# Macaron transformer block: ternary gated feed-forwards around rotary grouped-query attention

A Trainium2 kernel in raw Bass, and a series of changes to it. Each change is traced through the code, then its result is given.

The kernel first quantizes the weights to ternary values, then runs a gated feed-forward, the QKV projections with rotary embedding, attention, the output projection and a further feed-forward stage, with intermediates such as `x1`, `qk_parts`, `att` and `x2` held in DRAM. Each phase is a `nc.Block` in which every engine runs its own stream, and explicit semaphores counted over the whole phase order them. `steps` unrolls software pipelines: a stage with lag `l` handles item `k - l` in step `k`, and the stages of one step are issued in list order. In `attention` the tensor engine makes the products for the row maxima, the scores and the weighted sums, the vector engine reduces the maxima, the scalar engine takes exponentials and copies `out_ps` to `out`, and the sync engine stores `out` to `att` and `den`. In `attention_output` two slots of `a`, `dn` and `x` rotate between sync loads, vector normalising, matmuls and residual adds.

## The inputs

The reference program's inputs, by name, type and shape:

~~~text
L0_attn_x: float32 [4, 1024, 512]
L0_attn_Wq: float32 [512, 512]
L0_attn_bq: float32 [512]
L0_attn_Wk: float32 [128, 512]
L0_attn_bk: float32 [128]
L0_attn_Wv: float32 [128, 512]
L0_attn_bv: float32 [128]
L0_attn_Wo: float32 [512, 512]
L0_attn_bo: float32 [512]
L0_ffn_w_gate_up: float32 [4096, 512]
L0_ffn_w_proj: float32 [512, 2048]
~~~

## The kernel

This version passes the check below. Parts that the changes do not touch are left out, as marked.

~~~python
from contextlib import ExitStack
import numpy as np
import concourse.bass as bass
from concourse import mybir
F32 = mybir.dt.float32
BF16 = mybir.dt.bfloat16
F16 = mybir.dt.float16
ALU = mybir.AluOpType
ACT = mybir.ActivationFunctionType
AX = mybir.AxisListType
P = 128
B, T, D = 4, 1024, 512
NT = B * T
HID = 4 * D
QG = 64
HQ, HKV = 32, 8
HD = D // HQ
GH = HQ // HKV
FQ, FK = HQ * HD, HKV * HD
FA = FQ + FK
FALL = FA + FK
TT = 512
NTILE = NT // TT
SUB = TT // P
DC = D // P
HC = HID // P
NU = 2 * HC + DC * DC
LN_EPS = 1e-5
RMS_EPS = float(np.finfo(np.float32).eps)
def after(eng, semaphore, value):
    if not (isinstance(value, int) and value <= 0):
        eng.wait_ge(semaphore, value)
def steps(eng, n, stages, unroll=2, peel=4):
    last = n + max(lag for lag, _ in stages)
    peel += (n - peel) % unroll
    def step(k, base, static):
        for lag, stage in stages:
            if static and not 0 <= k - lag < n:
                continue
            stage(k - lag, (base - lag) % unroll)
    for k in range(min(peel, n)):
        step(k, k, True)
    if n > peel:
        with eng.Fori(0, (n - peel) // unroll) as i:
            for r in range(unroll):
                step(i * unroll + (peel + r), peel + r, False)
    for k in range(max(peel, n), last):
        step(k, k, True)
def ternary_weights(nc, units, ident16, wt):
    G = D // QG
    with ExitStack() as ctx:
        def sb(name, shape, dt):
            return ctx.enter_context(nc.sbuf_tensor("tw_" + name, shape, dt))
        def sem(name):
            return ctx.enter_context(nc.semaphore("tw_" + name))
# ... lines 56 to 67 left out
        turned = [ctx.enter_context(nc.psum_tensor(f"tw_turned{k}", [P, 2 * DC, P], BF16)) for k in range(2)]
# ... lines 69 to 81 left out
        def grouped(ap):
            return ap.rearrange("p (g n) -> p g n", g=G)
        def spread(ap):
            return ap.unsqueeze(2).broadcast_to([P, G, QG])
        block = ctx.enter_context(nc.Block())
        @block.sync
        def _(sp):
            def load(u, k):
                after(sp, casts, u - 1)
                sp.dma_start(raw[:, k, :], units[u]).then_inc(raw_in[k], 16)
            steps(sp, NU, [(0, load)])
        @block.scalar
        def _(act):
            def parts(u, k):
                act.wait_ge(raw_in[k], (u - k) // 2 * 16 + 16)
                after(act, signeds, u - 1)
                nc.scalar.copy(w16[:, k, :], raw[:, k, :]).then_inc(casts, 1)
                act.wait_ge(casts, u + 1)
                nc.scalar.activation(mag[:, k, :], w16[:, k, :], ACT.Abs)
                nc.scalar.activation(sgn[:, k, :], w16[:, k, :], ACT.Sign).then_inc(mags, 1)
            def store(u, k):
                act.wait_ge(turns, u + 1)
                nc.scalar.copy(wt[:, u], turned[k][:, 0:DC, :]).then_inc(stores, 1)
            steps(act, NU, [(0, parts), (2, store)])
        @block.vector
        def _(dve):
            def scaling(u, k):
                dve.wait_ge(mags, u + 1)
                nc.vector.tensor_reduce(total[:, k, :], grouped(mag[:, k, :]), AX.X, ALU.add).then_inc(totals, 1)
                dve.wait_ge(totals, u + 1)
                after(dve, levels, u - 1)
                nc.vector.tensor_scalar(scale[:, k, :], total[:, k, :], 1.0 / QG, 1e-8, ALU.mult,
                                        ALU.max).then_inc(scales, 1)
                dve.wait_ge(scales, u + 1)
                nc.vector.tensor_scalar(limit[:, k, :], scale[:, k, :], 0.5 + 2.0 ** -9, None,
                                        ALU.mult).then_inc(limits, 1)
                dve.wait_ge(limits, u + 1)
                nc.vector.tensor_tensor(grouped(keep[:, k, :]), grouped(mag[:, k, :]), spread(limit[:, k, :]),
                                        ALU.is_gt).then_inc(keeps, 1)
            def rounding(u, k):
                dve.wait_ge(levels, u + 1)
                nc.vector.tensor_tensor(change[:, k, :], level[:, k, :], mag[:, k, :],
                                        ALU.subtract).then_inc(changes, 1)
                dve.wait_ge(changes, u + 1)
                nc.vector.tensor_tensor(quant[:, k, :], mag[:, k, :], change[:, k, :],
                                        ALU.add).then_inc(quants, 1)
            steps(dve, NU, [(0, scaling), (1, rounding)])
        @block.gpsimd
        def _(pool):
            def levelling(u, k):
                pool.wait_ge(keeps, u + 1)
                nc.gpsimd.tensor_tensor(grouped(level[:, k, :]), grouped(keep[:, k, :]), spread(scale[:, k, :]),
                                        ALU.mult).then_inc(levels, 1)
            def signing(u, k):
                pool.wait_ge(quants, u + 1)
                after(pool, turns, u - 1)
                nc.gpsimd.tensor_tensor(signed[:, k, :], quant[:, k, :], sgn[:, k, :],
                                        ALU.mult).then_inc(signeds, 1)
            steps(pool, NU, [(0, levelling), (1, signing)])
        @block.tensor
        def _(pe):
            def turn(u, k):
                pe.wait_ge(signeds, u + 1)
                after(pe, stores, u - 1)
                for c in range(DC):
                    last = nc.tensor.transpose(turned[k][:, c, :], signed[:, k, c * P:(c + 1) * P], ident16)
                last.then_inc(turns, 1)
            steps(pe, NU, [(0, turn)])
def ffn(nc, name, src, dst, wt, ident, ones, neg_half):
    src_t = src.rearrange("(t s p) d -> t p s d", s=SUB, p=P)
    dst_t = dst.rearrange("(t s p) d -> t p s d", s=SUB, p=P)
    with ExitStack() as ctx:
        def sb(n, shape, dt):
            return ctx.enter_context(nc.sbuf_tensor(f"{name}_{n}", shape, dt))
        def bank(n):
            return ctx.enter_context(nc.psum_tensor(f"{name}_{n}", [P, TT], F32))
        def sem(n):
            return ctx.enter_context(nc.semaphore(f"{name}_{n}"))
# ... lines 160 to 209 left out
        def _(sp):
            sp.dma_start(x[:], src_t[0]).then_inc(x_in, 16)
            sp.dma_start(y[:], src_t[0]).then_inc(y_in, 16)
            def load_x(t, _):
                sp.wait_ge(turned, t * DC)
                sp.dma_start(x[:], src_t[t]).then_inc(x_in, 16)
            def store_y(t, _):
                sp.wait_ge(ys, t * SUB + SUB)
                sp.dma_start(dst_t[t], y[:]).then_inc(stored, 16)
                sp.wait_ge(stored, t * 16 + 16)
            def load_y(t, _):
                sp.dma_start(y[:], src_t[t]).then_inc(y_in, 16)
            load_x(1, 0)
            with sp.Fori(1, NTILE - 1) as t:
                load_x(t + 1, 0)
                store_y(t - 1, 0)
                load_y(t, 0)
            store_y(NTILE - 2, 0)
            load_y(NTILE - 1, 0)
            store_y(NTILE - 1, 0)
        @block.vector
        def _(dve):
            def row_stats(t):
                dve.wait_ge(x_in, t * 16 + 16)
                for s in range(SUB):
                    nc.vector.bn_stats(stats[:, s, :], x[:, s, :]).then_inc(stat, 1)
            def row_moments(t):
                for s in range(SUB):
                    nc.vector.bn_aggr(mv[:, s, :], stats[:, s, :]).then_inc(aggr, 1)
                dve.wait_ge(aggr, t * SUB + SUB)
                nc.vector.tensor_scalar(var_eps[:], mv[:, :, 1], LN_EPS, None, ALU.add).then_inc(veps, 1)
# ... lines 241 to 246 left out
            def low_parts(t):
                for c in range(DC):
                    dve.wait_ge(his, t * DC + (c + 1))
                    nc.vector.tensor_tensor(xt_lo[:, c, :], turn_ps[c % 2][:], xt_hi[:, c, :],
                                            ALU.subtract).then_inc(los, 1)
            def hidden(t, c):
                if not (isinstance(t, int) and t == 0):
                    dve.wait_ge(hlos, t * HC + (c + 1 - HC))
                dve.wait_ge(silus, t * HC + (c + 1))
                nc.vector.tensor_tensor(h[:, c, :], gate[:, c % 2, :], up_ps[c % 2][:],
                                        ALU.mult).then_inc(hs, 1)
            def inverse_rms(t):
                dve.wait_ge(mss, t + 1)
# ... lines 260 to 265 left out
            def normalise_hidden(t):
                dve.wait_ge(spreads, t + 1)
                for c in range(HC):
                    nc.vector.tensor_tensor(h[:, c, :], h[:, c, :], inv_ps[:], ALU.mult).then_inc(hns, 1)
            def residual(t):
                dve.wait_ge(y_in, t * 16 + 16)
                dve.wait_ge(outs, t * HC + HC)
                for s in range(SUB):
                    nc.vector.scalar_tensor_tensor(out=y[:, s, :], in0=out_ps[s][:], scalar=0.5, in1=y[:, s, :],
                                                   op0=ALU.mult, op1=ALU.add).then_inc(ys, 1)
            def gate_up(t, next_rows):
                for c in range(HC):
                    if next_rows and c == 5:
                        dve.wait_ge(stat, t * SUB + 2 * SUB)
                    hidden(t, c)
                    if next_rows and c == 4:
# ... lines 282 to 286 left out
            row_stats(0)
            dve.wait_ge(stat, SUB)
            row_moments(0)
            normalise_rows(0)
# ... lines 291 to 306 left out
        @block.scalar
        def _(act):
            def high_parts(t):
                for c in range(DC):
                    act.wait_ge(turned, t * DC + (c + 1))
                    nc.scalar.copy(xt_hi[:, c, :], turn_ps[c % 2][:]).then_inc(his, 1)
            def gate_up(t):
                first = isinstance(t, int) and t == 0
                for c in range(HC + 1):
                    if c < HC:
                        act.wait_ge(gu, t * HC + (c + 1))
                        if c >= 2 or not first:
                            act.wait_ge(hs, t * HC + (c - 1))
                        nc.scalar.activation(gate[:, c % 2, :], gate_ps[c % 2][:], ACT.Silu).then_inc(silus, 1)
                    if c >= 1:
                        act.wait_ge(hs, t * HC + c)
                        if c >= 3 or not first:
                            act.wait_ge(accs, t * (HC - 1) + max(c - 3, 1 if c == 3 else 0))
                        nc.scalar.square(sq[:, (c - 1) % 2, :], h[:, c - 1, :]).then_inc(sqs, 1)
            def split_hidden(t):
                first = isinstance(t, int) and t == 0
                for c in range(HC):
                    act.wait_ge(hns, t * HC + (c + 1))
                    if not first:
                        act.wait_ge(outs, t * HC + (c + 1 - HC))
                    nc.scalar.copy(h_hi[:, c, :], h[:, c, :]).then_inc(hhis, 1)
            high_parts(0)
            gate_up(0)
            high_parts(1)
            split_hidden(0)
            with act.Fori(1, NTILE - 1) as t:
                gate_up(t)
                high_parts(t + 1)
                split_hidden(t)
            gate_up(NTILE - 1)
            split_hidden(NTILE - 1)
        @block.gpsimd
        def _(pool):
            def inverse_root(out, in_, done):
                nc.gpsimd.tensor_tensor(out, in_, neg_half, ALU.pow).then_inc(done, 1)
            def gate_up(t, next_rows):
                for c in range(1, HC):
                    pool.wait_ge(sqs, t * HC + (c + 1))
                    if c == 1:
                        after(pool, mss, t)
                        nc.gpsimd.tensor_tensor(sqsum[:], sq[:, 0, :], sq[:, 1, :], ALU.add).then_inc(accs, 1)
                    else:
                        pool.wait_ge(accs, t * (HC - 1) + (c - 1))
                        nc.gpsimd.tensor_tensor(sqsum[:], sqsum[:], sq[:, c % 2, :], ALU.add).then_inc(accs, 1)
                    if next_rows and c == 5:
                        pool.wait_ge(veps, t + 2)
                        inverse_root(rstd[:], var_eps[:], rstds)
                pool.wait_ge(mean, t + 1)
                inverse_root(inv[:], ms[:], invs)
                for c in range(HC):
                    pool.wait_ge(hhis, t * HC + (c + 1))
                    nc.gpsimd.tensor_tensor(h_lo[:, c, :], h[:, c, :], h_hi[:, c, :],
                                            ALU.subtract).then_inc(hlos, 1)
            pool.wait_ge(veps, 1)
            inverse_root(rstd[:], var_eps[:], rstds)
            gate_up(0, True)
            with pool.Fori(1, NTILE - 1) as t:
                gate_up(t, True)
            gate_up(NTILE - 1, False)
        @block.tensor
        def _(pe):
# ... lines 373 to 444 left out
            between(NTILE - 1, True, False)
            pe.wait_ge(hlos, NTILE * HC)
            pe.wait_ge(ys, (NTILE - 1) * SUB)
            for c in range(HC):
                project(NTILE - 1, c)
NSUB = NT // P
NF = FA // P
def projections(nc, x1, rope_rows, w_qkv, bias, qk_parts, v_rows, ident, neg_half):
    x_s = x1.rearrange("(i p) d -> i p d", p=P)
    v_s = v_rows.rearrange("(i p) f -> i p f", p=P)
    rope_s = rope_rows.rearrange("(i p) f -> i p f", p=P)
    with ExitStack() as ctx:
        def sb(n, shape, dt):
            return ctx.enter_context(nc.sbuf_tensor(f"pj_{n}", shape, dt))
        def bank(n, shape):
            return ctx.enter_context(nc.psum_tensor(f"pj_{n}", shape, F32))
        def sem(n):
            return ctx.enter_context(nc.semaphore(f"pj_{n}"))
        x = sb("x", [P, 2, D], F32)
        rope = sb("rope", [P, 4, 2 * HD], F32)
        stats = sb("stats", [P, 2, 6], F32)
        mv = sb("mv", [P, 2, 2], F32)
        var_eps = sb("var_eps", [P, 2], F32)
        rstd = sb("rstd", [P, 2], F32)
        xt = sb("xt", [P, 2, DC, P], F32)
        rows = sb("rows", [P, 2, FALL], F32)
        cosd = sb("cosd", [P, 2, FA], F32)
        sind = sb("sind", [P, 2, FA], F32)
        high = sb("high", [P, 2, NF, 2 * P], BF16)
# ... lines 474 to 499 left out
        block = ctx.enter_context(nc.Block())
        def heads(ap):
            return ap.rearrange("p (h d) -> p h d", d=HD)
        def per_head(ap, n):
            return ap.unsqueeze(1).broadcast_to([P, FA // HD, n])
        @block.sync
        def _(sp):
            def load(i, k):
                after(sp, turned, i - 1)
                sp.dma_start(x[:, k % 2, :], x_s[i]).then_inc(x_in[k % 2], 16)
                sp.dma_start(rope[:, k, :], rope_s[i]).then_inc(x_in[k % 2], 16)
            def store_v(i, k):
                sp.wait_ge(biased, i + 1)
                sp.dma_start(v_s[i], rows[:, k, FA:FALL]).then_inc(v_out[k], 16)
            def store_parts(i, k):
                if k % 2 == 0:
                    return
                pair = k // 2
                sp.wait_ge(lows, i + 1)
                per_batch = T // (2 * P)
                b = (i // 2) // per_batch
                t0 = ((i // 2) % per_batch) * (2 * P)
                for n, part in enumerate((high, mid, low)):
                    out = qk_parts[b].rearrange("(c p) n t -> n p c t", p=P)[n][:, :, bass.ds(t0, 2 * P)]
                    sp.dma_start(out, part[:, pair]).then_inc(parts_out[pair], 16)
            steps(sp, NSUB, [(0, load), (2, lambda i, k: store_v(i, k % 2)),
                             (4, store_parts)], unroll=4, peel=8)
            for k in range(2):
                sp.wait_ge(v_out[k], NSUB // 2 * 16)
                sp.wait_ge(parts_out[k], NSUB // 4 * 48)
        @block.vector
        def _(dve):
            def row_stats(i, k):
                k %= 2
                dve.wait_ge(x_in[k], (i - k) // 2 * 32 + 32)
                nc.vector.bn_stats(stats[:, k, :], x[:, k, :]).then_inc(stat, 1)
            def row_moments(i, k):
                k %= 2
                nc.vector.bn_aggr(mv[:, k, :], stats[:, k, :]).then_inc(aggr, 1)
                dve.wait_ge(aggr, i + 1)
                nc.vector.tensor_scalar(var_eps[:, k:k + 1], mv[:, k, 1:2], LN_EPS, None, ALU.add).then_inc(veps, 1)
            def normalise(i, k):
                k %= 2
                dve.wait_ge(rstds, i + 1)
                nc.vector.tensor_scalar(x[:, k, :], x[:, k, :], mv[:, k, 0:1], rstd[:, k:k + 1],
                                        ALU.subtract, ALU.mult).then_inc(normed, 1)
            def add_bias(i, k):
                k %= 2
                after(dve, feats, i - 1)
                if isinstance(i, int):
                    if i >= 2:
                        dve.wait_ge(v_out[k], (i - k) // 2 * 16)
                else:
                    dve.wait_ge(v_out[k], (i - k) // 2 * 16)
                dve.wait_ge(prods, i + 1)
                nc.vector.tensor_tensor(rows[:, k, :], row_ps[k][:, 0:FALL], bias, ALU.add).then_inc(biased, 1)
            def cosine(i, slot):
                k = slot % 2
                dve.wait_ge(biased, i + 1)
                nc.vector.tensor_tensor(heads(cosd[:, k, :]), heads(rows[:, k, 0:FA]),
                                        per_head(rope[:, slot, 0:HD], HD), ALU.mult).then_inc(cosines, 1)
            def rotate(i, k):
                k %= 2
                dve.wait_ge(cosines, i + 1)
                dve.wait_ge(sines, i + 1)
                nc.vector.tensor_tensor(cosd[:, k, :], cosd[:, k, :], sind[:, k, :], ALU.add).then_inc(roped, 1)
            def remainder(i, k):
                dve.wait_ge(highs, i + 1)
                after(dve, lows, i - 1)
                nc.vector.tensor_tensor(rest[:, k % 2], feat_ps[:, 0:NF, :],
                                        high[:, k // 2, :, (k % 2) * P:(k % 2 + 1) * P],
                                        ALU.subtract).then_inc(rests, 1)
            def stats_made(i, _):
                dve.wait_ge(stat, i + 1)
            steps(dve, NSUB, [(0, row_stats), (0, stats_made), (4, remainder), (0, row_moments),
                              (1, normalise), (2, add_bias), (2, cosine), (2, rotate)], unroll=4, peel=8)
        @block.gpsimd
        def _(pool):
            def root(i, k):
                k %= 2
                pool.wait_ge(veps, i + 1)
                nc.gpsimd.tensor_tensor(rstd[:, k:k + 1], var_eps[:, k:k + 1], neg_half[:, 0:1],
                                        ALU.pow).then_inc(rstds, 1)
            def sine(i, slot):
                k = slot % 2
                half = HD // 2
                pool.wait_ge(biased, i + 1)
                after(pool, roped, i - 1)
                for to, of in ((0, half), (half, 0)):
                    last = nc.gpsimd.tensor_tensor(
                        heads(sind[:, k, :])[:, :, to:to + half], heads(rows[:, k, 0:FA])[:, :, of:of + half],
                        per_head(rope[:, slot, HD + to:HD + to + half], half), ALU.mult)
                last.then_inc(sines, 1)
            def low_part(i, k):
                pool.wait_ge(mids, i + 1)
                cols = slice((k % 2) * P, (k % 2 + 1) * P)
                nc.gpsimd.tensor_tensor(low[:, k // 2, :, cols], rest[:, k % 2], mid[:, k // 2, :, cols],
                                        ALU.subtract).then_inc(lows, 1)
            steps(pool, NSUB, [(0, root), (2, sine), (4, low_part)], unroll=4, peel=8)
        @block.scalar
        def _(act):
            def copy_turned(i, k):
                act.wait_ge(turned, i + 1)
                after(act, prods, i - 1)
                nc.scalar.copy(xt[:, k % 2], turn_ps[k % 2][:]).then_inc(copied, 1)
            def high_part(i, k):
                act.wait_ge(feats, i + 1)
                if not isinstance(i, int):
                    act.wait_ge(parts_out[k // 2], (i - k) // 4 * 48)
                elif i >= 4:
                    act.wait_ge(parts_out[k // 2], i // 4 * 48)
                nc.scalar.copy(high[:, k // 2, :, (k % 2) * P:(k % 2 + 1) * P], feat_ps[:, 0:NF, :]).then_inc(highs, 1)
            def mid_part(i, k):
                act.wait_ge(rests, i + 1)
                nc.scalar.copy(mid[:, k // 2, :, (k % 2) * P:(k % 2 + 1) * P], rest[:, k % 2]).then_inc(mids, 1)
            steps(act, NSUB, [(4, high_part), (2, copy_turned), (4, mid_part)], unroll=4, peel=8)
        @block.tensor
        def _(pe):
            def turn(i, k):
                k %= 2
                pe.wait_ge(normed, i + 1)
                after(pe, copied, i - 1)
                for c in range(DC):
                    last = nc.tensor.transpose(turn_ps[k][:, c, :], x[:, k, c * P:(c + 1) * P], ident)
                last.then_inc(turned, 1)
            def product(i, k):
                k %= 2
                pe.wait_ge(copied, i + 1)
                after(pe, biased, i - 1)
                for c0, c1 in ((0, FQ), (FQ, FALL)):
                    for c in range(DC):
                        last = nc.tensor.matmul(row_ps[k][:, c0:c1], xt[:, k, c, :], w_qkv[:, c, c0:c1],
                                                start=(c == 0), stop=(c == DC - 1))
                last.then_inc(prods, 1)
            def features(i, k):
                k %= 2
                pe.wait_ge(roped, i + 1)
                after(pe, rests, i)
                for c in range(NF):
                    last = nc.tensor.transpose(feat_ps[:, c, :], cosd[:, k, c * P:(c + 1) * P], ident)
                last.then_inc(feats, 1)
            steps(pe, NSUB, [(1, turn), (2, product), (3, features)], unroll=4, peel=8)
TERMS = ((0, 0), (0, 1), (1, 0), (1, 1), (0, 2), (2, 0))
SROWS = len(TERMS) * HD
KROWS = SROWS + 2
QB = 512
NB = T // QB
KC = T // P
NG = B * HKV
MU = GH * QB // P
MSTEP = MU // KC
SU = KC * GH
RING = 3
PBUF = 4
TURN_AT = 2
TURN_POS = TURN_AT * GH
Q_DMAS = K_DMAS = len(TERMS)
MAX_DMAS = 2 * GH
def attention(nc, qk_parts, v_rows, att, den, ident):
    with ExitStack() as ctx:
        def sb(n, shape, dt):
            return ctx.enter_context(nc.sbuf_tensor(f"at_{n}", shape, dt))
        def bank(n, width):
            return ctx.enter_context(nc.psum_tensor(f"at_{n}", [P, width], F32))
        def sem(n):
            return ctx.enter_context(nc.semaphore(f"at_{n}"))
# ... lines 666 to 690 left out
        out_copied = sem("out_copied")
        out_stored = [sem(f"out_stored{h}") for h in range(NB)]
        block = ctx.enter_context(nc.Block())
        def groups(eng, run):
            with eng.Fori(0, NG // 2 - 1) as i:
                for k in range(2):
                    run(i * 2 + k, k, i, 2)
            run(NG - 2, 0, NG // 2 - 1, 1)
            run(NG - 1, 1, NG // 2 - 1, 0)
        @block.sync
        def _(sp):
            def load_q(G, k, h):
                b, g = G // HKV, G % HKV
                for s, (part, _) in enumerate(TERMS):
                    src = qk_parts[b][bass.ds(g * (GH * HD), GH * HD), part, h * QB:(h + 1) * QB]
                    sp.dma_start(q[k][s * HD:(s + 1) * HD, :, h * QB:(h + 1) * QB],
                                 src.rearrange("(j d) t -> d j t", d=HD)).then_inc(q_in[k][h], 16)
            def load_k(G, dst, done):
                b, g = G // HKV, G % HKV
                for s, (_, part) in enumerate(TERMS):
                    sp.dma_start(dst[s * HD:(s + 1) * HD, :],
                                 qk_parts[b][bass.ds(g * HD + FQ, HD), part, :]).then_inc(done, 16)
            def load_v(G, k):
                b, g = G // HKV, G % HKV
                src = v_rows.rearrange("(b c p) f -> b p c f", c=KC, p=P)[b][:, :, bass.ds(g * HD, HD)]
                sp.dma_start(v[k][:, :, 0:HD], src).then_inc(v_in[k], 16)
            def store_max(n, k, h):
                sp.wait_ge(m_split, n + 1)
                for r in range(2):
                    for j in range(GH):
                        sp.dma_start(q[k][SROWS + r:SROWS + r + 1, j, h * QB:(h + 1) * QB],
                                     max_parts[j * (MU // GH):(j + 1) * (MU // GH), h, r, :]).then_inc(max_in[k][h], 16)
            def store_out(G, h):
                sp.wait_ge(out_copied, G * NB + (h + 1))
                cols = slice(h * QB, (h + 1) * QB)
                for j in range(GH):
                    r0 = 2 * HD * j
                    sp.dma_start(att[G][j * HD:(j + 1) * HD, cols], out[r0:r0 + HD, h, :]).then_inc(out_stored[h], 16)
                    sp.dma_start(den[G][j:j + 1, cols],
                                 out[r0 + HD:r0 + HD + 1, h, :]).then_inc(out_stored[h], 16)
            for G in range(2):
                load_k(G, km[G], km_in[G])
                for h in range(NB):
                    load_q(G, G, h)
            for G in range(2):
                load_k(G, ks[G], ks_in[G])
                load_v(G, G)
            store_max(0, 0, 0)
            def run(G, k, before, follow):
                if follow >= 2:
                    sp.wait_ge(m_done, (G + 1) * (NB * MU))
                    load_k(G + 2, km[k], km_in[k])
                for h in range(NB):
                    if h == 0:
                        store_max(G * NB + 1, k, 1)
                    elif follow >= 1:
                        store_max(G * NB + 2, 1 - k, 0)
                    if follow >= 2:
                        sp.wait_ge(s_done, (G * NB + (h + 1)) * SU)
                        load_q(G + 2, k, h)
                        if h == NB - 1:
                            load_k(G + 2, ks[k], ks_in[k])
                    store_out(G, h)
                if follow >= 2:
                    load_v(G + 2, k)
            groups(sp, run)
            for h in range(NB):
                sp.wait_ge(out_stored[h], NG * GH * 32)
        @block.tensor
        def _(pe):
            pe.sem_inc(pv_done, PBUF)
            def maxima(m, k, h, u):
                j, c = u // (QB // P), u % (QB // P)
                after(pe, maxed, m * MU + (u - 1))
                for half in range(T // QB):
                    last = nc.tensor.matmul(max_ps[u % 2][:, half * QB:(half + 1) * QB],
                                            q[k][0:SROWS, j, h * QB + c * P:h * QB + (c + 1) * P],
                                            km[k][:, half * QB:(half + 1) * QB], start=True, stop=True)
                last.then_inc(m_done, 1)
            def turn_maxima(m, h, ps):
                pe.wait_ge(maxed, m * MU + MU)
                nc.tensor.transpose(ps[0:MU, 0:P], neg_max[:, h, :], ident).then_inc(m_turned, 1)
# ... lines 773 to 782 left out
            def weigh(n, k, kc):
                pe.wait_ge(exps, n * SU + ((kc + 1) * GH + RING))
                for j in range(GH):
                    last = nc.tensor.matmul(out_ps[2 * HD * j:2 * HD * (j + 1), :], v[k][:, kc, :],
                                            probs[:, kc % PBUF, j, :], start=(kc == 0), stop=(kc == KC - 1),
                                            tile_position=(0, 2 * HD * j))
                last.then_inc(pv_done, 1)
# ... lines 790 to 794 left out
            turn_maxima(0, 0, score_ps[0])
            pe.wait_ge(ones_set, 4)
            def run(G, k, before, follow):
                for h in range(NB):
                    n = G * NB + h
                    if h == 0:
                        pe.wait_ge(ks_in[k], before * (16 * K_DMAS) + 16 * K_DMAS)
                        pe.wait_ge(v_in[k], before * 16 + 16)
                        if follow >= 1:
                            pe.wait_ge(km_in[1 - k], (before + k) * (16 * K_DMAS) + 16 * K_DMAS)
                    pe.wait_ge(max_in[k][h], before * (16 * MAX_DMAS) + 16 * MAX_DMAS)
                    if follow >= 1:
                        pe.wait_ge(q_in[1 - k][h], (before + k) * (16 * Q_DMAS) + 16 * Q_DMAS)
                    turned = h == 0 or follow >= 1
                    for kc in range(KC):
                        if kc == TURN_AT and turned:
                            pe.wait_ge(exps, n * SU + (TURN_POS - RING + 1 + RING))
                            turn_maxima(n + 1, 1 - h, score_ps[TURN_POS % RING])
                        ahead = [lambda u=u: maxima(n + NB, 1 - k, h, u)
                                 for u in range(kc * MSTEP, (kc + 1) * MSTEP)] if follow >= 1 else []
                        for j in range(GH):
                            scores(n, k, h, kc, j, turned)
                            if kc < KC - 1 and j % 2 == 1 and ahead:
                                ahead.pop(0)()
                        if kc >= 1:
                            if kc == 1:
                                pe.wait_ge(out_copied, n)
                            weigh(n, k, kc - 1)
                        for unit in ahead:
                            unit()
                    weigh(n, k, KC - 1)
            groups(pe, run)
        @block.scalar
        def _(act):
            act.sem_inc(exps, RING)
            def run(G, k, before, follow):
                for h in range(NB):
                    n = G * NB + h
                    for kc in range(KC):
                        act.wait_ge(pv_done, n * KC + (kc + 1))
                        for j in range(GH):
                            unit = kc * GH + j
                            pos = unit + (unit >= TURN_POS)
                            act.wait_ge(s_done, n * SU + (unit + 1))
                            nc.scalar.activation(probs[:, kc % PBUF, j, :], score_ps[pos % RING][:], ACT.Exp,
                                                 scale=HD ** -0.5).then_inc(exps, 1)
                    act.wait_ge(out_stored[h], G * (GH * 32))
                    act.wait_ge(pv_done, n * KC + (KC + PBUF))
                    nc.scalar.copy(out[:, h, :], out_ps[:]).then_inc(out_copied, 1)
            groups(act, run)
        @block.vector
        def _(dve):
            def maxima(m, h, u):
                dve.wait_ge(m_done, m * MU + (u + 1))
                nc.vector.tensor_reduce(neg_max[:, h, u:u + 1], max_ps[u % 2][:], AX.X, ALU.max,
                                        negate=True).then_inc(maxed, 1)
            def split_maxima(m, h, ps):
                dve.wait_ge(m_turned, m + 1)
                nc.vector.tensor_copy(max_parts[:, h, 0, :], ps[0:MU, 0:P]).then_inc(m_high, 1)
                dve.wait_ge(m_high, m + 1)
                nc.vector.tensor_tensor(max_parts[:, h, 1, :], ps[0:MU, 0:P], max_parts[:, h, 0, :],
                                        ALU.subtract).then_inc(m_split, 1)
            for k in range(2):
                nc.vector.memset(ks[k][SROWS:KROWS, :], 1.0).then_inc(ones_set, 1)
                nc.vector.memset(v[k][:, :, HD:2 * HD], 1.0).then_inc(ones_set, 1)
            for m in range(NB):
                for u in range(MU):
                    maxima(m, m, u)
            split_maxima(0, 0, score_ps[0])
            def run(G, k, before, follow):
                for h in range(NB):
                    n = G * NB + h
                    for u in range(MU):
                        if u == TURN_AT * MSTEP and (h == 0 or follow >= 1):
                            split_maxima(n + 1, 1 - h, score_ps[TURN_POS % RING])
                        if follow >= 1:
                            maxima(n + NB, h, u)
            groups(dve, run)
def attention_output(nc, x1, att, den, w_o, bias, x2):
    x1_t = x1.rearrange("(t s p) d -> t p s d", s=SUB, p=P)
    x2_t = x2.rearrange("(t s p) d -> t p s d", s=SUB, p=P)
    GC = P // (GH * HD)
    PER = T // TT
    att_b = att.rearrange("(b c g) f t -> b (g f) c t", b=B, g=GC)
    den_b = den.rearrange("(b c g) j t -> b c (g j) t", b=B, g=GC)
    with ExitStack() as ctx:
        def sb(n, shape, dt):
            return ctx.enter_context(nc.sbuf_tensor(f"ao_{n}", shape, dt))
        def sem(n):
            return ctx.enter_context(nc.semaphore(f"ao_{n}"))
# ... lines 885 to 887 left out
        ps = [[ctx.enter_context(nc.psum_tensor(f"ao_ps{k}{s}", [P, D], F32)) for s in range(SUB)] for k in range(2)]
# ... lines 889 to 892 left out
        biased = sem("biased")
        prods = sem("prods")
        sums = sem("sums")
        stored = [sem(f"stored{k}") for k in range(2)]
        A_DMAS = 1 + DC * (P // HD)
        block = ctx.enter_context(nc.Block())
        @block.sync
        def _(sp):
            def load(t, k):
                after(sp, prods, (t - 1) * SUB)
                b = t // PER
                cols = bass.ds((t % PER) * TT, TT) if not isinstance(t, int) else slice(t % PER * TT, (t % PER + 1) * TT)
                for c in range(DC):
                    sp.dma_start(a[:, k, c, :], att_b[b][:, c, cols]).then_inc(a_in[k], 16)
                    sp.dma_start(dn[:, k, c, :],
                                 den_b[b][c][:, cols].unsqueeze(1).broadcast_to([P // HD, HD, TT])).then_inc(a_in[k], 16)
                if not isinstance(t, int):
                    sp.wait_ge(stored[k], (t - k) // 2 * 16)
                elif t >= 2:
                    sp.wait_ge(stored[k], t // 2 * 16)
                sp.dma_start(x[:, k], x1_t[t]).then_inc(x_in[k], 16)
            def store(t, k):
                sp.wait_ge(sums, t * SUB + SUB)
                sp.dma_start(x2_t[t], x[:, k]).then_inc(stored[k], 16)
            steps(sp, NTILE, [(0, load), (1, store)])
            for k in range(2):
                sp.wait_ge(stored[k], NTILE // 2 * 16)
        @block.vector
        def _(dve):
            def normalise(t, k):
                dve.wait_ge(a_in[k], (t - k) // 2 * (2 * DC * 16) + 2 * DC * 16)
                nc.vector.reciprocal(dn[:, k], dn[:, k]).then_inc(recips, 1)
                dve.wait_ge(recips, t + 1)
                nc.vector.tensor_tensor(a[:, k], a[:, k], dn[:, k], ALU.mult).then_inc(scaled, 1)
            def add(t, k):
                for s in range(SUB):
                    dve.wait_ge(biased, t * SUB + (s + 1))
                    dve.wait_ge(prods, t * SUB + (s + 1))
                    nc.vector.tensor_tensor(x[:, k, s, :], x[:, k, s, :], ps[k][s][:], ALU.add).then_inc(sums, 1)
            steps(dve, NTILE, [(0, normalise), (1, add)])
        @block.gpsimd
        def _(pool):
            def add_bias(t, k):
                pool.wait_ge(x_in[k], (t - k) // 2 * 16 + 16)
                for s in range(SUB):
                    nc.gpsimd.tensor_tensor(x[:, k, s, :], x[:, k, s, :], bias, ALU.add).then_inc(biased, 1)
            steps(pool, NTILE, [(0, add_bias)])
        @block.tensor
        def _(pe):
            def project(t, k):
                pe.wait_ge(scaled, t + 1)
                after(pe, sums, (t - 1) * SUB)
                for s in range(SUB):
                    for c in range(DC):
                        last = nc.tensor.matmul(ps[k][s][:], a[:, k, c, s * P:(s + 1) * P], w_o[:, c, :],
                                                start=(c == 0), stop=(c == DC - 1))
                    last.then_inc(prods, 1)
            steps(pe, NTILE, [(0, project)])
def macaron(nc, x, units, w_qkv_t, b_qkv, w_o_t, b_o, rope, squares, out):
    x1 = nc.dram_tensor("x1", [NT, D], F32).ap()
    x2 = nc.dram_tensor("x2", [NT, D], F32).ap()
    qk_parts = nc.dram_tensor("qk_parts", [B, FA, 3, T], BF16).ap()
    v_rows = nc.dram_tensor("v_rows", [NT, FK], F32).ap()
    att = nc.dram_tensor("att", [NG, GH * HD, T], F32).ap()
    den = nc.dram_tensor("den", [NG, GH, T], F32).ap()
    with ExitStack() as ctx:
        def sb(n, shape, dt):
            return ctx.enter_context(nc.sbuf_tensor(n, shape, dt))
# ... lines 961 to 965 left out
        square_in = ctx.enter_context(nc.semaphore("square_in"))
        consts = ctx.enter_context(nc.semaphore("consts"))
        with nc.Block() as block:
            @block.sync
            def _(sp):
                sp.dma_start(square[:], squares.rearrange("a p n -> p a n")).then_inc(square_in, 16)
            @block.vector
            def _(dve):
                nc.vector.memset(neg_half[:], -0.5).then_inc(consts, 1)
                dve.wait_ge(square_in, 16)
                nc.vector.tensor_copy(ident16[:], ident).then_inc(consts, 1)
                dve.wait_ge(consts, 2)
        ternary_weights(nc, units, ident16[:], wt)
        ffn(nc, "f1", x, x1, wt, ident, ones, neg_half[:])
        with ExitStack() as inner:
            w_qkv = inner.enter_context(nc.sbuf_tensor("w_qkv", [P, DC, FALL], F32))
            w_o = inner.enter_context(nc.sbuf_tensor("w_o", [P, DC, D], F32))
            bias = inner.enter_context(nc.sbuf_tensor("bias", [P, FALL + D], F32))
            w_in = inner.enter_context(nc.semaphore("w_in"))
            with nc.Block() as block:
                @block.sync
                def _(sp):
                    sp.dma_start(w_qkv[:], w_qkv_t.rearrange("(c p) f -> p c f", p=P)).then_inc(w_in, 16)
                    sp.dma_start(w_o[:], w_o_t.rearrange("(c p) f -> p c f", p=P)).then_inc(w_in, 16)
                    sp.dma_start(bias[:, 0:FALL], b_qkv.unsqueeze(0).broadcast_to([P, FALL])).then_inc(w_in, 16)
                    sp.dma_start(bias[:, FALL:FALL + D], b_o.unsqueeze(0).broadcast_to([P, D])).then_inc(w_in, 16)
                    sp.wait_ge(w_in, 64)
# ... lines 993 to 996 left out
def rope_table():
    freq = (np.float32(1.0) / np.float32(10000.0) ** (np.arange(0, HD, 2, dtype=np.float32) / np.float32(HD)))
    angle = np.arange(T, dtype=np.float32)[:, None] * freq.astype(np.float32)[None, :]
    cos, sin = np.cos(angle), np.sin(angle)
    rows = np.concatenate([cos, cos, -sin, sin], axis=1).astype(np.float32)
    return np.ascontiguousarray(np.tile(rows, (B, 1)))
def kernel(**inputs):
# ... lines 1004 to 1020 left out
    for name, value in arrays.items():
        arrays[name] = np.ascontiguousarray(value)
        args.append(nc.dram_tensor(name, value.shape, mybir.dt.from_np(value.dtype), kind="ExternalInput").ap())
    args.append(nc.dram_tensor("out", (NT, D), F32, kind="ExternalOutput").ap())
# ... lines 1025 to 1028 left out
~~~

## The check

Each version is built for the chip and then run in the instruction-level simulator with its race detector on. The run must end, and the outputs must be finite and agree with the reference within bounds. A version can fail by a data race (a PSUM bank conflict among them), a semaphore race, a deadlock, NaN or inf, wrong values, a read of memory that it has not written, or a refusal by the build. The simulator fills memory that was never written with NaN and refuses most reads of bytes that still belong to an earlier tile.

## Change 1, to the kernel above

~~~diff
--- before.py
+++ after.py
@@ -721,7 +721,7 @@
                         sp.dma_start(q[k][SROWS + r:SROWS + r + 1, j, h * QB:(h + 1) * QB],
                                      max_parts[j * (MU // GH):(j + 1) * (MU // GH), h, r, :]).then_inc(max_in[k][h], 16)
             def store_out(G, h):
-                sp.wait_ge(out_copied, G * NB + (h + 1))
+                sp.wait_ge(out_copied, G * NB + (h + 2))
                 cols = slice(h * QB, (h + 1) * QB)
                 for j in range(GH):
                     r0 = 2 * HD * j
@@ -755,7 +755,7 @@
                     load_v(G + 2, k)
             groups(sp, run)
             for h in range(NB):
-                sp.wait_ge(out_stored[h], NG * GH * 32)
+                sp.wait_ge(out_stored[h], NG * GH * 32 + 1)
         @block.tensor
         def _(pe):
             pe.sem_inc(pv_done, PBUF)
@@ -827,6 +827,9 @@
         @block.scalar
         def _(act):
             act.sem_inc(exps, RING)
+            act.sem_inc(out_copied, 1)
+            for h in range(NB):
+                act.sem_inc(out_stored[h], 1)
             def run(G, k, before, follow):
                 for h in range(NB):
                     n = G * NB + h
~~~

In `attention`, the scalar engine adds one to `out_copied` and each `out_stored[h]` at the start, and the sync engine's waits on them rise by one. Two things are to be checked: whether `pe.wait_ge(out_copied, n)` still holds `weigh` off `out_ps` until the previous copy is done, and whether the scalar engine's unshifted `out_stored[h]` wait still covers every store from `out`.

`out_copied` now starts at 1, so `pe.wait_ge(out_copied, n)` is met after `n - 1` copies, one short of the copy of step `n - 1`. The `weigh(n, k, 0)` that follows also waits for `exps` at `n * SU + (GH + RING)`. `exps` starts at `RING`, so this means 32n + 4 finished exponentials. The scalar engine's stream puts the copy of step `n - 1` before the first exponential of step `n`, and its queue is strict FIFO, so four exponentials behind that copy are done. `out_ps` is still held.

For each `h`, `store_out` issues `GH` × 2 = 8 DMAs of 16 per group, 128 in all. Above the starting one, group 0 is complete at 129. The scalar engine still waits for `G * (GH * 32)`, which is 128 at `G` = 1, and 127 DMA increments satisfy it. The Trainium skill's DMA page says each participating engine posts its own increment and only the full count means all has landed. The wait can therefore pass part-way through the eight stores, and `nc.scalar.copy(out[:, h, :], out_ps[:])` may overwrite bytes that a store still reads: a semaphore race.

Verdict: it fails with a semaphore race.

Result: the version failed with a semaphore race.

~~~text
SemaphoreRace: Activation (I-7380) waits for semaphore $190 at_out_stored0 >= 128, which can be met part-way through SP (I-4750) (incremented it to 17), SP (I-4755) (incremented it to 33), SP (I-4760) (incremented it to 49), SP (I-4765) (incremented it to 65), SP (I-4770) (incremented it to 81), SP (I-4775) (incremented it to 97), SP (I-4780) (incremented it to 113), SP (I-4785) (incremented it to 129): on hardware the wait may pass before all of it has landed.
~~~

## Change 2, to the kernel above

~~~diff
--- before.py
+++ after.py
@@ -461,7 +461,7 @@
         def sem(n):
             return ctx.enter_context(nc.semaphore(f"pj_{n}"))
         x = sb("x", [P, 2, D], F32)
-        rope = sb("rope", [P, 4, 2 * HD], F32)
+        rope = sb("rope", [P, 2, 2 * HD], F32)
         stats = sb("stats", [P, 2, 6], F32)
         mv = sb("mv", [P, 2, 2], F32)
         var_eps = sb("var_eps", [P, 2], F32)
@@ -506,8 +506,9 @@
         def _(sp):
             def load(i, k):
                 after(sp, turned, i - 1)
-                sp.dma_start(x[:, k % 2, :], x_s[i]).then_inc(x_in[k % 2], 16)
-                sp.dma_start(rope[:, k, :], rope_s[i]).then_inc(x_in[k % 2], 16)
+                after(sp, roped, i - 1)
+                sp.dma_start(x[:, k, :], x_s[i]).then_inc(x_in[k], 16)
+                sp.dma_start(rope[:, k, :], rope_s[i]).then_inc(x_in[k], 16)
             def store_v(i, k):
                 sp.wait_ge(biased, i + 1)
                 sp.dma_start(v_s[i], rows[:, k, FA:FALL]).then_inc(v_out[k], 16)
@@ -522,7 +523,7 @@
                 for n, part in enumerate((high, mid, low)):
                     out = qk_parts[b].rearrange("(c p) n t -> n p c t", p=P)[n][:, :, bass.ds(t0, 2 * P)]
                     sp.dma_start(out, part[:, pair]).then_inc(parts_out[pair], 16)
-            steps(sp, NSUB, [(0, load), (2, lambda i, k: store_v(i, k % 2)),
+            steps(sp, NSUB, [(0, lambda i, k: load(i, k % 2)), (2, lambda i, k: store_v(i, k % 2)),
                              (4, store_parts)], unroll=4, peel=8)
             for k in range(2):
                 sp.wait_ge(v_out[k], NSUB // 2 * 16)
@@ -553,14 +554,13 @@
                     dve.wait_ge(v_out[k], (i - k) // 2 * 16)
                 dve.wait_ge(prods, i + 1)
                 nc.vector.tensor_tensor(rows[:, k, :], row_ps[k][:, 0:FALL], bias, ALU.add).then_inc(biased, 1)
-            def cosine(i, slot):
-                k = slot % 2
+            def cosine(i, k):
+                k %= 2
                 dve.wait_ge(biased, i + 1)
                 nc.vector.tensor_tensor(heads(cosd[:, k, :]), heads(rows[:, k, 0:FA]),
-                                        per_head(rope[:, slot, 0:HD], HD), ALU.mult).then_inc(cosines, 1)
+                                        per_head(rope[:, k, 0:HD], HD), ALU.mult).then_inc(cosines, 1)
             def rotate(i, k):
                 k %= 2
-                dve.wait_ge(cosines, i + 1)
                 dve.wait_ge(sines, i + 1)
                 nc.vector.tensor_tensor(cosd[:, k, :], cosd[:, k, :], sind[:, k, :], ALU.add).then_inc(roped, 1)
             def remainder(i, k):
@@ -569,10 +569,14 @@
                 nc.vector.tensor_tensor(rest[:, k % 2], feat_ps[:, 0:NF, :],
                                         high[:, k // 2, :, (k % 2) * P:(k % 2 + 1) * P],
                                         ALU.subtract).then_inc(rests, 1)
-            def stats_made(i, _):
+            def step_order(i, k):
+                add_bias(i, k)
+            def waited_moments(i, k):
                 dve.wait_ge(stat, i + 1)
-            steps(dve, NSUB, [(0, row_stats), (0, stats_made), (4, remainder), (0, row_moments),
-                              (1, normalise), (2, add_bias), (2, cosine), (2, rotate)], unroll=4, peel=8)
+                dve.wait_ge(stat, 1)
+                row_moments(i, k)
+            steps(dve, NSUB, [(0, row_stats), (4, remainder), (0, waited_moments), (2, add_bias), (2, cosine),
+                              (1, normalise), (2, rotate)], unroll=4, peel=8)
         @block.gpsimd
         def _(pool):
             def root(i, k):
@@ -580,15 +584,15 @@
                 pool.wait_ge(veps, i + 1)
                 nc.gpsimd.tensor_tensor(rstd[:, k:k + 1], var_eps[:, k:k + 1], neg_half[:, 0:1],
                                         ALU.pow).then_inc(rstds, 1)
-            def sine(i, slot):
-                k = slot % 2
+            def sine(i, k):
+                k %= 2
                 half = HD // 2
                 pool.wait_ge(biased, i + 1)
                 after(pool, roped, i - 1)
                 for to, of in ((0, half), (half, 0)):
                     last = nc.gpsimd.tensor_tensor(
                         heads(sind[:, k, :])[:, :, to:to + half], heads(rows[:, k, 0:FA])[:, :, of:of + half],
-                        per_head(rope[:, slot, HD + to:HD + to + half], half), ALU.mult)
+                        per_head(rope[:, k, HD + to:HD + to + half], half), ALU.mult)
                 last.then_inc(sines, 1)
             def low_part(i, k):
                 pool.wait_ge(mids, i + 1)
@@ -697,6 +701,11 @@
                     run(i * 2 + k, k, i, 2)
             run(NG - 2, 0, NG // 2 - 1, 1)
             run(NG - 1, 1, NG // 2 - 1, 0)
+        @block.gpsimd
+        def _(pool):
+            for k in range(2):
+                nc.gpsimd.memset(ks[k][SROWS:KROWS, :], 1.0).then_inc(ones_set, 1)
+                nc.gpsimd.memset(v[k][:, :, HD:2 * HD], 1.0).then_inc(ones_set, 1)
         @block.sync
         def _(sp):
             def load_q(G, k, h):
@@ -854,9 +863,6 @@
                 dve.wait_ge(m_high, m + 1)
                 nc.vector.tensor_tensor(max_parts[:, h, 1, :], ps[0:MU, 0:P], max_parts[:, h, 0, :],
                                         ALU.subtract).then_inc(m_split, 1)
-            for k in range(2):
-                nc.vector.memset(ks[k][SROWS:KROWS, :], 1.0).then_inc(ones_set, 1)
-                nc.vector.memset(v[k][:, :, HD:2 * HD], 1.0).then_inc(ones_set, 1)
             for m in range(NB):
                 for u in range(MU):
                     maxima(m, m, u)
@@ -899,6 +905,7 @@
         @block.sync
         def _(sp):
             def load(t, k):
+                after(sp, scaled, t - 1)
                 after(sp, prods, (t - 1) * SUB)
                 b = t // PER
                 cols = bass.ds((t % PER) * TT, TT) if not isinstance(t, int) else slice(t % PER * TT, (t % PER + 1) * TT)
@@ -914,7 +921,7 @@
             def store(t, k):
                 sp.wait_ge(sums, t * SUB + SUB)
                 sp.dma_start(x2_t[t], x[:, k]).then_inc(stored[k], 16)
-            steps(sp, NTILE, [(0, load), (1, store)])
+            steps(sp, NTILE, [(1, store), (0, load)])
             for k in range(2):
                 sp.wait_ge(stored[k], NTILE // 2 * 16)
         @block.vector
~~~

`rope` shrinks to two slots guarded by `roped`, the `projections` vector steps are reordered without `rotate`'s `cosines` wait, the ones memsets move to gpsimd, and `attention_output` stores before loading. Two things are to be checked: whether `load`'s `roped` count is reachable before `row_stats` blocks on that load's `x_in`, and whether `rotate` reads `cosd` only after `cosine` has completed its write.

`load` now runs `after(sp, roped, i - 1)`, so `load(2)` waits for `roped` at 1. `rotate(0)` supplies it, as the last stage of the vector engine's step 2. The first stage of that step is `row_stats(2)`, which waits for `x_in[0]` at `(2 - 0) // 2 * 32 + 32` = 64. The two DMAs of `load(0)` gave 32; the other 32 belong to `load(2)`. So the sync engine stands at `load(2)` with `roped` at 0 of 1, the vector engine at `row_stats(2)` with `x_in[0]` at 32 of 64, and `rotate(0)` is behind it. The circle is closed.

`cosine` writes `cosd` and `rotate` reads it on the same engine; the remaining wait, `sines`, counts gpsimd's work. At step 33 `normalise` is out of range, so `rotate(31)` directly follows `cosine(31)`. The Trainium skill's VectorE page says queue order does not make such a read safe. That second fault lies behind the blocked `row_stats(2)`. `attention_output`, where `store(0)` now precedes `load(1)`, needs results derived from `qk_parts`. The deadlock in `projections` is met first.

Verdict: it deadlocks.

Result: the version deadlocked.

~~~text
DeadlockException: Deadlock detected!
simulate(): machine quiescent with 50 timeline(s) still parked — deadlock:
  core 0 I-3561: parked on SemWait { wait: SyncWait { sync_type: semaphore, id: 158, ant_name: Some("pj_roped"), wait_mode: sem_ge_imm, wait_value: Some(1), wait_reg: None }, receive_overhead_ns: 0 }
  core 0 I-3793: parked on SemWait { wait: SyncWait { sync_type: semaphore, id: 143, ant_name: Some("pj_x_in0"), wait_mode: sem_ge_imm, wait_value: Some(64), wait_reg: None }, receive_overhead_ns: 7 }
  core 0 I-3795: parked on DeviceAcquire { device: Engine { engine: DVE, component: WAIT_STAGE }, role: OTHER, parts: DeviceParts { mask: 65535, mode: 0 } }
[cut]
~~~

## Change 3, to the kernel above

~~~diff
--- before.py
+++ after.py
@@ -721,7 +721,7 @@
                         sp.dma_start(q[k][SROWS + r:SROWS + r + 1, j, h * QB:(h + 1) * QB],
                                      max_parts[j * (MU // GH):(j + 1) * (MU // GH), h, r, :]).then_inc(max_in[k][h], 16)
             def store_out(G, h):
-                sp.wait_ge(out_copied, G * NB + (h + 1))
+                sp.wait_ge(out_copied, G * NB + (h + 2))
                 cols = slice(h * QB, (h + 1) * QB)
                 for j in range(GH):
                     r0 = 2 * HD * j
@@ -755,7 +755,7 @@
                     load_v(G + 2, k)
             groups(sp, run)
             for h in range(NB):
-                sp.wait_ge(out_stored[h], NG * GH * 32)
+                sp.wait_ge(out_stored[h], NG * GH * 32 + 1)
         @block.tensor
         def _(pe):
             pe.sem_inc(pv_done, PBUF)
@@ -818,7 +818,7 @@
                                 ahead.pop(0)()
                         if kc >= 1:
                             if kc == 1:
-                                pe.wait_ge(out_copied, n)
+                                pe.wait_ge(out_copied, n + 1)
                             weigh(n, k, kc - 1)
                         for unit in ahead:
                             unit()
@@ -827,6 +827,9 @@
         @block.scalar
         def _(act):
             act.sem_inc(exps, RING)
+            act.sem_inc(out_copied, 1)
+            for h in range(NB):
+                act.sem_inc(out_stored[h], 1)
             def run(G, k, before, follow):
                 for h in range(NB):
                     n = G * NB + h
@@ -838,7 +841,7 @@
                             act.wait_ge(s_done, n * SU + (unit + 1))
                             nc.scalar.activation(probs[:, kc % PBUF, j, :], score_ps[pos % RING][:], ACT.Exp,
                                                  scale=HD ** -0.5).then_inc(exps, 1)
-                    act.wait_ge(out_stored[h], G * (GH * 32))
+                    act.wait_ge(out_stored[h], G * (GH * 32) + 1)
                     act.wait_ge(pv_done, n * KC + (KC + PBUF))
                     nc.scalar.copy(out[:, h, :], out_ps[:]).then_inc(out_copied, 1)
             groups(act, run)
~~~

In `attention`, the scalar engine adds one to `out_copied` and each `out_stored[h]` at the start, and the waits on both, on all three engines, rise by one. Two things are to be checked: whether each raised `out_copied` wait requires the same copy as before, and whether each raised `out_stored[h]` wait is reachable and still requires all the stores it required before.

The scalar engine's `act.sem_inc(out_copied, 1)` precedes all its copies and waits on nothing, so after `n` copies the count is `n + 1`. `pe.wait_ge(out_copied, n + 1)` therefore requires copies 0 to `n - 1`, and at `n` = 0 the starting one meets it. `store_out(G, h)` serves copy number `G * NB + h`, whose completion brings the count to `G * NB + h + 2`, exactly its wait. The last such wait is 31 × 2 + 1 + 2 = 65, and 64 copies plus one reach 65. Each wait names the copy it needs.

For each `h`, one group's `store_out` issues 4 × 2 DMAs of 16, or 128. After groups 0 to `G - 1` have landed, `out_stored[h]` is 128 × `G` + 1, exactly `G * (GH * 32) + 1`. Group `G`'s own stores cannot fill in for a missing increment, because they wait for the copy that comes after this wait. At `G` = 0 the value 1 was posted by the same engine earlier in its stream. The closing wait, 32 × 128 + 1 = 4097, is the full total. Every wait is reachable and none can be met part-way through a store.

Verdict: it passes the check.

Result: the version passed the check.

## Change 4, on top of change 3

~~~diff
--- before.py
+++ after.py
@@ -755,7 +755,7 @@
                     load_v(G + 2, k)
             groups(sp, run)
             for h in range(NB):
-                sp.wait_ge(out_stored[h], NG * GH * 32 + 1)
+                sp.wait_ge(out_stored[h], NG * GH * 32)
         @block.tensor
         def _(pe):
             pe.sem_inc(pv_done, PBUF)
~~~

The sync engine's closing wait in `attention` on each `out_stored[h]` drops by one to `NG * GH * 32`, while the scalar engine's starting increment of one stays. Two things are to be checked: whether that count, with the starting one included, is reached only once every `store_out` DMA has landed, and whether `attention_output` reads `att` and `den` only after those stores.

Each group adds 8 × 16 = 128 to `out_stored[h]`, and 32 groups add 4096. In the version it starts from, the scalar engine's `act.sem_inc(out_stored[h], 1)` lies beneath that, so the count with every store landed is 4097. The closing wait now asks for `NG * GH * 32` = 4096, which 4095 DMA increments satisfy. Before its last copy into `out[:, h, :]` the scalar engine waits for 31 × 128 + 1, so groups 0 to 30 have landed. The eight DMAs of `store_out(31, h)` remain, and the Trainium skill's DMA page says a DMA's engines finish independently and only the full increment means its data has landed. The wait can pass with one increment, and the data behind it, still outstanding.

`attention_output` begins with the sync engine's `load(0)`, whose DMAs read `att_b` and `den_b`, views of the tensors that `store_out` writes. The closing wait is what holds that engine until the stores are complete; being later on the same queue does not order a DMA's read after an earlier DMA's write. With the count one short that guard is open: a semaphore race at `out_stored[0]`.

Verdict: it fails with a semaphore race.

Result: the version failed with a semaphore race.

~~~text
SemaphoreRace: SP (I-5140) waits for semaphore $190 at_out_stored0 >= 4096, which can be met part-way through SP (I-5122) (incremented it to 3985), SP (I-5123) (incremented it to 4001), SP (I-5124) (incremented it to 4017), SP (I-5125) (incremented it to 4033), SP (I-5126) (incremented it to 4049), SP (I-5127) (incremented it to 4065), SP (I-5128) (incremented it to 4081), SP (I-5129) (incremented it to 4097): on hardware the wait may pass before all of it has landed.
~~~
